# A change to a kernel

A Trainium2 kernel in Tile. Each change is traced through the code before it is run; then its result is given, and at the end why.

## The kernel

This version passes the check below.

~~~python
from collections import deque
from contextlib import ExitStack
import concourse.bass as bass
import concourse.tile as tile
from concourse import mybir
from concourse.masks import make_identity
from concourse._compat import with_exitstack
F32 = mybir.dt.float32
AF = mybir.ActivationFunctionType
ALU = mybir.AluOpType
AX = mybir.AxisListType
P = 128
GB = 4
NEG_INF = -1e30
LN_EPS = 1e-5
@with_exitstack
def tile_cross_attention_block(
    ctx: ExitStack,
    tc: tile.TileContext,
    x: bass.AP,
    c: bass.AP,
    Wq: bass.AP,
    Wk: bass.AP,
    Wv: bass.AP,
    Wo: bass.AP,
    W1: bass.AP,
    W2: bass.AP,
    bq: bass.AP,
    bk: bass.AP,
    b1: bass.AP,
    bv: bass.AP,
    bo: bass.AP,
    b2: bass.AP,
    ln1_g: bass.AP,
    ln1_b: bass.AP,
    ln2_g: bass.AP,
    ln2_b: bass.AP,
    out: bass.AP,
):
    nc = tc.nc
    B, S, D = x.shape
    assert S == P
    DFF = W1.shape[1]
    H = 16
    DK = D // H
    KC = D // P
    FC = DFF // P
    NG = B // GB
    GT = GB * P
    NS = P // 32
    HH = H // 2
    QSCALE = 1.0 / DK ** 0.5
    ctx.enter_context(tc.manual_schedule(engines={mybir.EngineType.PE}))
    const = ctx.enter_context(tc.tile_pool(name="const", bufs=1))
    loads = ctx.enter_context(tc.tile_pool(name="loads", bufs=2))
    proj = ctx.enter_context(tc.tile_pool(name="proj", bufs=2))
    soft = ctx.enter_context(tc.tile_pool(name="soft", bufs=2))
    ffn = ctx.enter_context(tc.tile_pool(name="ffn", bufs=2))
    small = ctx.enter_context(tc.tile_pool(name="small", bufs=4))
    ps_2 = ctx.enter_context(tc.tile_pool(name="ps_2", bufs=2, space=bass.MemoryType.PSUM))
    ps_1 = ctx.enter_context(tc.tile_pool(name="ps_1", bufs=4, space=bass.MemoryType.PSUM))
    def load(g):
        xg = loads.tile([P, GB, D], F32, tag="xg", name=f"xg_{g}")
        cg = loads.tile([P, GB, D], F32, tag="cg", name=f"cg_{g}")
        nc.sync.dma_start(xg, x[g * GB : (g + 1) * GB].rearrange("b p d -> p b d"))
        nc.sync.dma_start(cg, c[g * GB : (g + 1) * GB].rearrange("b p d -> p b d"))
        return xg, cg
    loaded = {0: load(0)}
    def weight(w, name):
        n = w.shape[0] // P
        t = const.tile([P, n, w.shape[1]], F32, tag=name, name=name)
        nc.scalar.dma_start(t, w.rearrange("(k p) n -> p k n", p=P))
        return t
    def column(v, name):
        t = const.tile([P, v.shape[1]], F32, tag=name, name=name)
        nc.scalar.dma_start(t, v)
        return t
    def row(v, name):
        t = const.tile([P, v.shape[1]], F32, tag=name, name=name)
        nc.scalar.dma_start(t, v.to_broadcast([P, v.shape[1]]))
        return t
    ident = const.tile([P, P], F32, tag="ident", name="ident")
    make_identity(nc, ident)
    wq = weight(Wq, "wq")
    wk = weight(Wk, "wk")
    wv = weight(Wv, "wv")
    bq_c = column(bq, "bq_c")
    bk_c = column(bk, "bk_c")
    bv_r = row(bv, "bv_r")
    wo = weight(Wo, "wo")
    bo_r = row(bo, "bo_r")
    g1_r = row(ln1_g, "g1_r")
    be1_r = row(ln1_b, "be1_r")
    w1 = weight(W1, "w1")
    b1_c = column(b1, "b1_c")
    w2 = weight(W2, "w2")
    b2_r = row(b2, "b2_r")
    g2_r = row(ln2_g, "g2_r")
    be2_r = row(ln2_b, "be2_r")
    eps = const.tile([P, 1], F32, tag="eps", name="eps")
    nc.gpsimd.memset(eps, LN_EPS)
    neg = const.tile([P, P], F32, tag="neg", name="neg")
    nc.gpsimd.memset(neg, 0.0)
    nc.gpsimd.affine_select(
        out=neg, in_=neg, compare_op=ALU.is_gt, fill=NEG_INF, base=0,
        pattern=[[-1, P]], channel_multiplier=1,
    )
    live = const.tile([P, 1], F32, tag="live", name="live")
    nc.gpsimd.memset(live, 1.0)
    nc.gpsimd.affine_select(
        out=live, in_=live, compare_op=ALU.is_gt, fill=0.0, base=0,
        pattern=[[0, 1]], channel_multiplier=1,
    )
    half4 = const.tile([P, 2, NS], F32, tag="half4", name="half4")
    half = const.tile([P, 2], F32, tag="half", name="half")
    nc.gpsimd.memset(half4, 1.0)
    for e in range(2):
        nc.gpsimd.affine_select(
            out=half4[:, e, :], in_=half4[:, e, :], compare_op=ALU.is_ge, fill=0.0,
            base=-DK * e, pattern=[[-32, NS]], channel_multiplier=1,
        )
        nc.gpsimd.affine_select(
            out=half4[:, e, :], in_=half4[:, e, :], compare_op=ALU.is_ge, fill=0.0,
            base=DK * e + DK - 1, pattern=[[32, NS]], channel_multiplier=-1,
        )
    nc.vector.tensor_reduce(half, half4, AX.X, ALU.add)
    bkh = const.tile([P, KC, 2], F32, tag="bkh", name="bkh")
    for m in range(KC):
        nc.vector.tensor_scalar(bkh[:, m, :], half, bk_c[:, m : m + 1], None, ALU.mult)
    bqs_c = const.tile([P, KC], F32, tag="bqs_c", name="bqs_c")
    nc.vector.tensor_scalar(bqs_c, bq_c, QSCALE, None, ALU.mult)
    be1b_r = const.tile([P, D], F32, tag="be1b_r", name="be1b_r")
    nc.gpsimd.tensor_tensor(be1b_r, be1_r, b2_r, ALU.add)
    vzs = []
    for i in range(2):
        vz = const.tile([P, GB, HH, 4, DK], F32, tag=f"vz{i}", name=f"vz{i}")
        nc.gpsimd.memset(vz, 0.0)
        vzs.append(vz)
    def bank(name):
        return ps_1.tile([P, 512], F32, tag="ps1", name=name)
    def pair(name):
        return ps_2.tile([P, 2, 512], F32, tag="ps2", name=name)
    states = {}
    dense = deque()
    def add(us, fn, *args):
        dense.append((us, fn, args))
    done_us = [0.0]
    def run_dense(us):
        done_us[0] -= us
        while dense and done_us[0] < 0:
            cost, fn, args = dense.popleft()
            fn(*args)
            done_us[0] += cost
        if not dense:
            done_us[0] = 0.0
    def transposed(src, dst, k, name):
        pt = bank(f"{name}_{k}")
        for b in range(GB):
            nc.tensor.transpose(
                pt[:, b * P : (b + 1) * P], src[:, b, k * P : (k + 1) * P], ident
            )
        nc.scalar.copy(dst[:, k, :], pt)
    def start_group(g):
        st = states[g] = {}
        xg, cg = loaded.pop(g)
        st["xg"], st["cg"] = xg, cg
        st["xT"] = proj.tile([P, KC, GT], F32, tag="xT", name=f"xT_{g}", bufs=1)
        st["cT"] = proj.tile([P, KC, GT], F32, tag="cT", name=f"cT_{g}", bufs=1)
        st["qT"] = proj.tile([P, KC, GT], F32, tag="qT", name=f"qT_{g}")
        st["kT"] = proj.tile([P, KC, 2, GT], F32, tag="kT", name=f"kT_{g}")
        st["vz"] = vzs[g % 2]
        st["xb"] = proj.tile([P, GB, D], F32, tag="xb", name=f"xb_{g}")
        nc.gpsimd.tensor_tensor(
            st["xb"], xg, bo_r[:, None, :].to_broadcast([P, GB, D]), ALU.add
        )
        st["t1"] = ffn.tile([P, GB, D], F32, tag="t1", name=f"t1_{g}")
    def do_transpose(g, which, k):
        st = states[g]
        transposed(st[which + "g"], st[which + "T"], k, f"pt{which}_{g}")
    def do_q(g, m):
        st = states[g]
        pq = bank(f"pq_{g}_{m}")
        for k in range(KC):
            nc.tensor.matmul(
                pq, wq[:, k, m * P : (m + 1) * P], st["xT"][:, k, :],
                start=(k == 0), stop=(k == KC - 1),
            )
        nc.scalar.activation(
            st["qT"][:, m, :], pq, AF.Identity, bias=bqs_c[:, m : m + 1], scale=QSCALE
        )
    def do_k(g, m):
        st = states[g]
        pk = bank(f"pk_{g}_{m}")
        for k in range(KC):
            nc.tensor.matmul(
                pk, wk[:, k, m * P : (m + 1) * P], st["cT"][:, k, :],
                start=(k == 0), stop=(k == KC - 1),
            )
        nc.scalar.activation(
            st["kT"][:, m, 0, :], pk, AF.Identity, bias=bkh[:, m, 0:1], scale=half[:, 0:1]
        )
        nc.vector.tensor_scalar(
            st["kT"][:, m, 1, :], pk, bk_c[:, m : m + 1], half[:, 1:2], ALU.add, ALU.mult
        )
    def do_v(g, b):
        st = states[g]
        pv = bank(f"pv_{g}_{b}")
        for k in range(KC):
            nc.tensor.matmul(
                pv[:, :D], st["cT"][:, k, b * P : (b + 1) * P], wv[:, k, :],
                start=(k == 0), stop=(k == KC - 1),
            )
        nc.vector.tensor_tensor(
            st["vz"][:, b, :, 0:4:3, :],
            pv[:, :D].rearrange("p (r e d) -> p r e d", e=2, d=DK),
            bv_r.rearrange("p (r e d) -> p r e d", e=2, d=DK),
            ALU.add,
        )
    def queue_projections(g):
        add(0.0, start_group, g)
        for k in range(KC):
            add(0.44, do_transpose, g, "x", k)
        for k in range(KC):
            add(0.44, do_transpose, g, "c", k)
        for m in range(KC):
            add(1.72, do_q, g, m)
            add(1.72, do_k, g, m)
        for b in range(GB):
            add(0.86, do_v, g, b)
    def scores(g, b):
        st = states[g]
        cols = slice(b * P, (b + 1) * P)
        sps = [pair(f"pss_{g}_{b}_{t}") for t in range(2)]
        for m in range(KC):
            for r in range(NS):
                strip = slice(32 * r, 32 * r + 32)
                nc.tensor.matmul(
                    sps[r // 2][:, r % 2, m * 256 : (m + 1) * 256].rearrange(
                        "p (e j) -> p e j", e=2
                    ),
                    st["qT"][strip, m, cols],
                    st["kT"][strip, m, :, cols],
                    start=True, stop=True,
                )
        sm = soft.tile([P, H, P], F32, tag="sm", name=f"sm_{g}_{b}")
        nmx = small.tile([P, H], F32, tag="nmx", name=f"nmx_{g}_{b}")
        for t in range(2):
            part = slice(t * HH, (t + 1) * HH)
            nc.vector.tensor_tensor(
                sm[:, part, :],
                sps[t].rearrange("p r (n j) -> p (r n) j", j=P),
                neg[:, None, :].to_broadcast([P, HH, P]),
                ALU.add,
            )
            nc.vector.tensor_reduce(
                nmx[:, part], sm[:, part, :], AX.X, ALU.max, negate=True
            )
            if t == 0:
                nc.gpsimd.tensor_tensor(
                    sm[:, part, :], sm[:, part, :],
                    nmx[:, part, None].to_broadcast([P, HH, P]), ALU.add,
                )
        part = slice(0, HH)
        nc.scalar.activation(sm[:, part, :], sm[:, part, :], AF.Exp)
        for n in range(HH, H):
            nc.scalar.activation(
                sm[:, n, :], sm[:, n, :], AF.Exp, bias=nmx[:, n : n + 1], scale=1.0
            )
        sums = small.tile([P, H], F32, tag="sums", name=f"sums_{g}_{b}")
        for t in range(2):
            part = slice(t * HH, (t + 1) * HH)
            nc.vector.tensor_reduce(sums[:, part], sm[:, part, :], AX.X, ALU.add)
        rs = small.tile([P, KC, NS, 2], F32, tag="rs", name=f"rs_{g}_{b}")
        nc.vector.reciprocal(
            rs.rearrange("p m r e -> p r m e"),
            sums.rearrange("p (r m e) -> p r m e", m=KC, e=2),
        )
        rb = soft.tile([P, H, DK], F32, tag="rb", name=f"rb_{g}_{b}")
        nc.gpsimd.tensor_scalar(
            rb,
            rs.rearrange("p m r e -> p (m r e)")[:, :, None].to_broadcast([P, H, DK]),
            live, 1.0, ALU.mult, ALU.mult,
        )
        st["sm", b], st["rb", b] = sm, rb
    def turn(g, b):
        st = states[g]
        sm = st.pop(("sm", b))
        pT = soft.tile([P, H, P], F32, tag="pT", name=f"pT_{g}_{b}")
        for t in range(2):
            pt = pair(f"ptp_{g}_{b}_{t}")
            for i in range(HH):
                nc.tensor.transpose(
                    pt[:, i // 4, (i % 4) * P : (i % 4 + 1) * P], sm[:, HH * t + i, :], ident
                )
            src = pt.rearrange("p r j -> p (r j)")
            dst = pT[:, HH * t : HH * (t + 1), :].rearrange("p h i -> p (h i)")
            nc.scalar.copy(dst, src)
        st["pT", b] = pT
    def weigh(g, b):
        st = states[g]
        pT, rb = st.pop(("pT", b)), st.pop(("rb", b))
        pr = bank(f"pr_{g}_{b}")
        for m in range(KC):
            nc.tensor.transpose(
                pr[:, m * P : (m + 1) * P],
                rb[:, m * HH : (m + 1) * HH, :].rearrange("p h d -> p (h d)"),
                ident,
            )
        rT = soft.tile([P, KC * P], F32, tag="rT", name=f"rT_{g}_{b}")
        nc.scalar.copy(rT, pr[:, : KC * P])
        pc = bank(f"pc_{g}_{b}")
        for m in range(KC):
            for e in range(2):
                for j in range(NS):
                    nc.tensor.matmul(
                        pc[32 * j : 32 * j + 32, m * P : (m + 1) * P],
                        st["vz"][:, b, 4 * m + j, 2 * e : 2 * e + 2, :].rearrange(
                            "p e d -> p (e d)"
                        ),
                        pT[:, 4 * j + 2 * m + e, :],
                        start=(e == 0), stop=(e == 1),
                    )
        cxT = soft.tile([P, KC * P], F32, tag="cxT", name=f"cxT_{g}_{b}")
        nc.vector.tensor_tensor(cxT, pc[:, : KC * P], rT, ALU.mult)
        st["cxT", b] = cxT
    def attention_out(g, b):
        st = states[g]
        cxT = st.pop(("cxT", b))
        po = bank(f"po_{g}_{b}")
        for k in range(KC):
            nc.tensor.matmul(
                po[:, :D], cxT[:, k * P : (k + 1) * P], wo[:, k, :],
                start=(k == 0), stop=(k == KC - 1),
            )
        t1 = st["t1"][:, b, :]
        nc.vector.tensor_tensor(t1, po[:, :D], st["xb"][:, b, :], ALU.add)
        stats(t1, mv_of(g)[:, 1, b, :], f"st1_{g}_{b}")
    mvs = {}
    def mv_of(g):
        if g not in mvs:
            mvs[g] = small.tile([P, 2, GB, 2], F32, tag="mv", name=f"mv_{g}")
        return mvs[g]
    def stats(t, mv, name):
        bs = small.tile([P, 6], F32, tag="bs", name=name)
        nc.vector.bn_stats(bs, t)
        nc.vector.bn_aggr(mv, bs)
    def norms(g):
        mv = mvs.pop(g)
        lo, hi = (0 if g > 0 else 1), (2 if g < NG else 1)
        sd = small.tile([P, 2, GB, 1], F32, tag="sd", name=f"sd_{g}")
        nb = small.tile([P, 2, GB, 1], F32, tag="nb", name=f"nb_{g}")
        sl = slice(lo, hi)
        nc.scalar.activation(
            sd[:, sl], mv[:, sl, :, 1:2], AF.Sqrt, bias=eps, scale=1.0
        )
        nc.vector.reciprocal(sd[:, sl], sd[:, sl])
        nc.vector.scalar_tensor_tensor(
            nb[:, sl], mv[:, sl, :, 0:1], -1.0, sd[:, sl], ALU.mult, ALU.mult
        )
        if g < NG:
            st = states[g]
            z = st["t1"]
            x1 = ffn.tile([P, GB, D], F32, tag="x1", name=f"x1_{g}", bufs=1)
            x1b = ffn.tile([P, GB, D], F32, tag="x1b", name=f"x1b_{g}")
            for b in range(GB):
                nc.scalar.activation(
                    z[:, b, :], z[:, b, :], AF.Identity,
                    bias=nb[:, 1, b, :], scale=sd[:, 1, b, :],
                )
                nc.gpsimd.tensor_tensor(z[:, b, :], z[:, b, :], g1_r, ALU.mult)
                nc.gpsimd.tensor_tensor(x1[:, b, :], z[:, b, :], be1_r, ALU.add)
            nc.gpsimd.tensor_tensor(
                x1b, z, be1b_r[:, None, :].to_broadcast([P, GB, D]), ALU.add
            )
            st["x1"], st["x1b"] = x1, x1b
            st["x1T"] = ffn.tile([P, KC, GT], F32, tag="x1T", name=f"x1T_{g}")
            st["hT"] = ffn.tile([P, FC, GT], F32, tag="hT", name=f"hT_{g}", bufs=1)
        if g > 0:
            t2 = states[g - 1]["t2"]
            for b in range(GB):
                nc.scalar.activation(
                    t2[:, b, :], t2[:, b, :], AF.Identity,
                    bias=nb[:, 0, b, :], scale=sd[:, 0, b, :],
                )
            nc.gpsimd.tensor_tensor(
                t2, t2, g2_r[:, None, :].to_broadcast([P, GB, D]), ALU.mult
            )
            nc.gpsimd.tensor_tensor(
                t2, t2, be2_r[:, None, :].to_broadcast([P, GB, D]), ALU.add
            )
            nc.gpsimd.dma_start(
                out[(g - 1) * GB : g * GB].rearrange("b p d -> p b d"), t2
            )
            del states[g - 1]
    def do_x1T(g, k):
        st = states[g]
        transposed(st["x1"], st["x1T"], k, f"ptn_{g}")
    def hidden(g, f):
        st = states[g]
        ph = bank(f"ph_{g}_{f}")
        for k in range(KC):
            nc.tensor.matmul(
                ph, w1[:, k, f * P : (f + 1) * P], st["x1T"][:, k, :],
                start=(k == 0), stop=(k == KC - 1),
            )
        nc.scalar.activation(
            st["hT"][:, f, :], ph, AF.Relu, bias=b1_c[:, f : f + 1], scale=1.0
        )
    def second(g, b):
        st = states[g]
        if b == 0:
            st["t2"] = ffn.tile([P, GB, D], F32, tag="t2", name=f"t2_{g}")
        py = bank(f"py_{g}_{b}")
        for f in range(FC):
            nc.tensor.matmul(
                py[:, :D], st["hT"][:, f, b * P : (b + 1) * P], w2[:, f, :],
                start=(f == 0), stop=(f == FC - 1),
            )
        t2 = st["t2"][:, b, :]
        nc.vector.tensor_tensor(t2, py[:, :D], st["x1b"][:, b, :], ALU.add)
        stats(t2, mv_of(g + 1)[:, 0, b, :], f"st2_{g}_{b}")
    def queue_feed_forward(g):
        for k in range(KC):
            add(0.44, do_x1T, g, k)
        for f in range(FC):
            add(1.72, hidden, g, f)
        for b in range(GB):
            add(3.45, second, g, b)
    if NG > 1:
        loaded[1] = load(1)
    queue_projections(0)
    run_dense(1e9)
    done_us[0] = 0.0
    NSEQ = B
    for s in range(NSEQ + 1):
        g, b = divmod(s, GB)
        pg, pb = divmod(s - 1, GB)
        if b == 0 and g + 1 < NG:
            queue_projections(g + 1)
        if b == 1 and g > 0:
            queue_feed_forward(g - 1)
        if s > 0:
            turn(pg, pb)
        run_dense(1.7)
        if s < NSEQ:
            scores(g, b)
        run_dense(1.7)
        if s > 0:
            weigh(pg, pb)
        run_dense(2.6)
        if s > 0:
            attention_out(pg, pb)
            if pb == GB - 1:
                norms(pg)
        if b == 1 and g + 2 < NG:
            loaded[g + 2] = load(g + 2)
        run_dense(4.3)
    run_dense(1e9)
    queue_feed_forward(NG - 1)
    run_dense(1e9)
    norms(NG)
_PLAIN = ["x", "ctx_1024", "L0_xattn_Wq", "L0_xattn_Wk", "L0_xattn_Wv", "L0_xattn_Wo", "L0_xattn_W1", "L0_xattn_W2"]
_COLUMNS = ["L0_xattn_bq", "L0_xattn_bk", "L0_xattn_b1"]
_ROWS = ["L0_xattn_bv", "L0_xattn_bo", "L0_xattn_b2", "L0_xattn_ln1_g", "L0_xattn_ln1_b", "L0_xattn_ln2_g", "L0_xattn_ln2_b"]
_OUTS = [((128, 128, 256), "float32")]
def kernel(**inputs):
    import numpy as _np
    import concourse.bacc as _bacc
    import concourse.tile as _tile
    from concourse import mybir as _mybir
    from concourse.bass_utils import run_bass_kernel_spmd as _run
    nc = _bacc.Bacc("TRN2", target_bir_lowering=False, num_devices=1)
    arrays, args = {}, []
    for name in _PLAIN + _COLUMNS + _ROWS:
        a = _np.asarray(inputs[name])
        if name in _COLUMNS:
            a = a.reshape(-1, P).T
        elif name in _ROWS:
            a = a.reshape(1, -1)
        a = _np.ascontiguousarray(a)
        arrays[f"in_{name}_dram"] = a
        args.append(nc.dram_tensor(f"in_{name}_dram", a.shape, _mybir.dt.from_np(a.dtype), kind="ExternalInput").ap())
    for i, (shape, dtype) in enumerate(_OUTS):
        dt = _mybir.dt.from_np(_np.dtype(dtype))
        args.append(nc.dram_tensor(f"out_{i}_dram", shape, dt, kind="ExternalOutput").ap())
    with _tile.TileContext(nc) as tc:
        tile_cross_attention_block(tc, *args)
    r = _run(nc, [arrays], core_ids=[0])
    got = tuple(r.results[0][f"out_{i}_dram"] for i in range(len(_OUTS)))
    return got[0]
~~~

## The check

Each version is built for the chip and then run in the instruction-level simulator with its race detector on. The run must end, and the outputs must be finite and agree with the reference within bounds. A version can fail by a data race, a semaphore race, a deadlock, NaN or inf, wrong values, a read of memory that it has not written, or a refusal by the build. The simulator fills memory that was never written with NaN and refuses most reads of bytes that still belong to an earlier tile. Tile gives a tile its slot at its first write; tiles of one tag take their slots in the order in which the code first writes them, while other ready work may be reordered; a deadlock over slots is found when the kernel is built.

## Change 1, to the kernel above

~~~diff
--- before.py
+++ after.py
@@ -50,7 +50,10 @@
     NS = P // 32
     HH = H // 2
     QSCALE = 1.0 / DK ** 0.5
-    ctx.enter_context(tc.manual_schedule(engines={mybir.EngineType.PE}))
+    ET = mybir.EngineType
+    ctx.enter_context(
+        tc.manual_schedule(engines={ET.PE, ET.DVE, ET.Activation, ET.Pool})
+    )
     const = ctx.enter_context(tc.tile_pool(name="const", bufs=1))
     loads = ctx.enter_context(tc.tile_pool(name="loads", bufs=2))
     proj = ctx.enter_context(tc.tile_pool(name="proj", bufs=2))
@@ -142,41 +145,52 @@
         return ps_2.tile([P, 2, 512], F32, tag="ps2", name=name)
     states = {}
     dense = deque()
+    later = deque()
     def add(us, fn, *args):
         dense.append((us, fn, args))
-    done_us = [0.0]
-    def run_dense(us):
-        done_us[0] -= us
-        while dense and done_us[0] < 0:
-            cost, fn, args = dense.popleft()
-            fn(*args)
-            done_us[0] += cost
-        if not dense:
-            done_us[0] = 0.0
-    def transposed(src, dst, k, name):
+    def taker(queue):
+        owed = [0.0]
+        def take(us):
+            owed[0] += us
+            while queue and owed[0] > 0:
+                cost, fn, args = queue.popleft()
+                fn(*args)
+                owed[0] -= cost
+            if not queue:
+                owed[0] = min(owed[0], 0.0)
+        return take
+    run_dense, run_later = taker(dense), taker(later)
+    def transposed(src, dst, k, name, on_act=True):
         pt = bank(f"{name}_{k}")
         for b in range(GB):
             nc.tensor.transpose(
                 pt[:, b * P : (b + 1) * P], src[:, b, k * P : (k + 1) * P], ident
             )
-        nc.scalar.copy(dst[:, k, :], pt)
+        if on_act:
+            nc.scalar.copy(dst[:, k, :], pt)
+        else:
+            nc.vector.tensor_copy(dst[:, k, :], pt)
+    def add_bo(g):
+        st = states[g]
+        nc.gpsimd.tensor_tensor(
+            st["xb"], st["xg"], bo_r[:, None, :].to_broadcast([P, GB, D]), ALU.add
+        )
     def start_group(g):
         st = states[g] = {}
-        xg, cg = loaded.pop(g)
-        st["xg"], st["cg"] = xg, cg
+        st["xg"], st["cg"] = loaded.pop(g)
         st["xT"] = proj.tile([P, KC, GT], F32, tag="xT", name=f"xT_{g}", bufs=1)
         st["cT"] = proj.tile([P, KC, GT], F32, tag="cT", name=f"cT_{g}", bufs=1)
         st["qT"] = proj.tile([P, KC, GT], F32, tag="qT", name=f"qT_{g}")
         st["kT"] = proj.tile([P, KC, 2, GT], F32, tag="kT", name=f"kT_{g}")
         st["vz"] = vzs[g % 2]
         st["xb"] = proj.tile([P, GB, D], F32, tag="xb", name=f"xb_{g}")
-        nc.gpsimd.tensor_tensor(
-            st["xb"], xg, bo_r[:, None, :].to_broadcast([P, GB, D]), ALU.add
-        )
         st["t1"] = ffn.tile([P, GB, D], F32, tag="t1", name=f"t1_{g}")
+        later.append((2.4, add_bo, (g,)))
     def do_transpose(g, which, k):
-        st = states[g]
-        transposed(st[which + "g"], st[which + "T"], k, f"pt{which}_{g}")
+        if g not in states:
+            start_group(g)
+        st = states[g]
+        transposed(st[which + "g"], st[which + "T"], k, f"pt{which}_{g}", which == "x")
     def do_q(g, m):
         st = states[g]
         pq = bank(f"pq_{g}_{m}")
@@ -216,12 +230,8 @@
             bv_r.rearrange("p (r e d) -> p r e d", e=2, d=DK),
             ALU.add,
         )
+    TURNS = [(which, k) for which in "xc" for k in range(KC)]
     def queue_projections(g):
-        add(0.0, start_group, g)
-        for k in range(KC):
-            add(0.44, do_transpose, g, "x", k)
-        for k in range(KC):
-            add(0.44, do_transpose, g, "c", k)
         for m in range(KC):
             add(1.72, do_q, g, m)
             add(1.72, do_k, g, m)
@@ -242,38 +252,42 @@
                     st["kT"][strip, m, :, cols],
                     start=True, stop=True,
                 )
-        sm = soft.tile([P, H, P], F32, tag="sm", name=f"sm_{g}_{b}")
-        nmx = small.tile([P, H], F32, tag="nmx", name=f"nmx_{g}_{b}")
+        st["sps", b] = sps
+        st["sm", b] = soft.tile([P, H, P], F32, tag="sm", name=f"sm_{g}_{b}")
+        st["nmx", b] = small.tile([P, H], F32, tag="nmx", name=f"nmx_{g}_{b}")
+    def mask(g, b, t):
+        st = states[g]
+        part = slice(t * HH, (t + 1) * HH)
+        nc.vector.tensor_tensor(
+            st["sm", b][:, part, :],
+            st["sps", b][t].rearrange("p r (n j) -> p (r n) j", j=P),
+            neg[:, None, :].to_broadcast([P, HH, P]),
+            ALU.add,
+        )
+    def maximum(g, b, t):
+        st = states[g]
+        part = slice(t * HH, (t + 1) * HH)
+        sm, nmx = st["sm", b], st["nmx", b]
+        nc.vector.tensor_reduce(nmx[:, part], sm[:, part, :], AX.X, ALU.max, negate=True)
+        nc.gpsimd.tensor_tensor(
+            sm[:, part, :], sm[:, part, :],
+            nmx[:, part, None].to_broadcast([P, HH, P]), ALU.add,
+        )
+    def exponential(g, b, t):
+        sm = states[g]["sm", b]
+        part = slice(t * HH, (t + 1) * HH)
+        nc.scalar.activation(sm[:, part, :], sm[:, part, :], AF.Exp)
+    def sums(g, b):
+        st = states[g]
+        sm = st["sm", b]
+        su = small.tile([P, H], F32, tag="su", name=f"su_{g}_{b}")
         for t in range(2):
             part = slice(t * HH, (t + 1) * HH)
-            nc.vector.tensor_tensor(
-                sm[:, part, :],
-                sps[t].rearrange("p r (n j) -> p (r n) j", j=P),
-                neg[:, None, :].to_broadcast([P, HH, P]),
-                ALU.add,
-            )
-            nc.vector.tensor_reduce(
-                nmx[:, part], sm[:, part, :], AX.X, ALU.max, negate=True
-            )
-            if t == 0:
-                nc.gpsimd.tensor_tensor(
-                    sm[:, part, :], sm[:, part, :],
-                    nmx[:, part, None].to_broadcast([P, HH, P]), ALU.add,
-                )
-        part = slice(0, HH)
-        nc.scalar.activation(sm[:, part, :], sm[:, part, :], AF.Exp)
-        for n in range(HH, H):
-            nc.scalar.activation(
-                sm[:, n, :], sm[:, n, :], AF.Exp, bias=nmx[:, n : n + 1], scale=1.0
-            )
-        sums = small.tile([P, H], F32, tag="sums", name=f"sums_{g}_{b}")
-        for t in range(2):
-            part = slice(t * HH, (t + 1) * HH)
-            nc.vector.tensor_reduce(sums[:, part], sm[:, part, :], AX.X, ALU.add)
+            nc.vector.tensor_reduce(su[:, part], sm[:, part, :], AX.X, ALU.add)
         rs = small.tile([P, KC, NS, 2], F32, tag="rs", name=f"rs_{g}_{b}")
         nc.vector.reciprocal(
             rs.rearrange("p m r e -> p r m e"),
-            sums.rearrange("p (r m e) -> p r m e", m=KC, e=2),
+            su.rearrange("p (r m e) -> p r m e", m=KC, e=2),
         )
         rb = soft.tile([P, H, DK], F32, tag="rb", name=f"rb_{g}_{b}")
         nc.gpsimd.tensor_scalar(
@@ -281,10 +295,10 @@
             rs.rearrange("p m r e -> p (m r e)")[:, :, None].to_broadcast([P, H, DK]),
             live, 1.0, ALU.mult, ALU.mult,
         )
-        st["sm", b], st["rb", b] = sm, rb
+        st["rb", b] = rb
     def turn(g, b):
         st = states[g]
-        sm = st.pop(("sm", b))
+        sm = st["sm", b]
         pT = soft.tile([P, H, P], F32, tag="pT", name=f"pT_{g}_{b}")
         for t in range(2):
             pt = pair(f"ptp_{g}_{b}_{t}")
@@ -292,9 +306,10 @@
                 nc.tensor.transpose(
                     pt[:, i // 4, (i % 4) * P : (i % 4 + 1) * P], sm[:, HH * t + i, :], ident
                 )
-            src = pt.rearrange("p r j -> p (r j)")
-            dst = pT[:, HH * t : HH * (t + 1), :].rearrange("p h i -> p (h i)")
-            nc.scalar.copy(dst, src)
+            nc.scalar.copy(
+                pT[:, HH * t : HH * (t + 1), :].rearrange("p h i -> p (h i)"),
+                pt.rearrange("p r j -> p (r j)"),
+            )
         st["pT", b] = pT
     def weigh(g, b):
         st = states[g]
@@ -320,8 +335,13 @@
                         pT[:, 4 * j + 2 * m + e, :],
                         start=(e == 0), stop=(e == 1),
                     )
+        st["pc", b], st["rT", b] = pc, rT
+    def context(g, b):
+        st = states[g]
         cxT = soft.tile([P, KC * P], F32, tag="cxT", name=f"cxT_{g}_{b}")
-        nc.vector.tensor_tensor(cxT, pc[:, : KC * P], rT, ALU.mult)
+        nc.vector.tensor_tensor(
+            cxT, st.pop(("pc", b))[:, : KC * P], st.pop(("rT", b)), ALU.mult
+        )
         st["cxT", b] = cxT
     def attention_out(g, b):
         st = states[g]
@@ -332,8 +352,11 @@
                 po[:, :D], cxT[:, k * P : (k + 1) * P], wo[:, k, :],
                 start=(k == 0), stop=(k == KC - 1),
             )
+        st["po", b] = po
+    def attention_sum(g, b):
+        st = states[g]
         t1 = st["t1"][:, b, :]
-        nc.vector.tensor_tensor(t1, po[:, :D], st["xb"][:, b, :], ALU.add)
+        nc.vector.tensor_tensor(t1, st.pop(("po", b))[:, :D], st["xb"][:, b, :], ALU.add)
         stats(t1, mv_of(g)[:, 1, b, :], f"st1_{g}_{b}")
     mvs = {}
     def mv_of(g):
@@ -344,12 +367,33 @@
         bs = small.tile([P, 6], F32, tag="bs", name=name)
         nc.vector.bn_stats(bs, t)
         nc.vector.bn_aggr(mv, bs)
+    def gain1(g, b):
+        st = states[g]
+        z = st["t1"]
+        nc.gpsimd.tensor_tensor(z[:, b, :], z[:, b, :], g1_r, ALU.mult)
+        nc.gpsimd.tensor_tensor(st["x1"][:, b, :], z[:, b, :], be1_r, ALU.add)
+    def residual1(g):
+        st = states[g]
+        nc.gpsimd.tensor_tensor(
+            st["x1b"], st["t1"], be1b_r[:, None, :].to_broadcast([P, GB, D]), ALU.add
+        )
+    def gain2(g):
+        t2 = states[g]["t2"]
+        nc.gpsimd.tensor_tensor(
+            t2, t2, g2_r[:, None, :].to_broadcast([P, GB, D]), ALU.mult
+        )
+    def store(g):
+        t2 = states[g]["t2"]
+        nc.gpsimd.tensor_tensor(
+            t2, t2, be2_r[:, None, :].to_broadcast([P, GB, D]), ALU.add
+        )
+        nc.gpsimd.dma_start(out[g * GB : (g + 1) * GB].rearrange("b p d -> p b d"), t2)
+        del states[g]
     def norms(g):
         mv = mvs.pop(g)
-        lo, hi = (0 if g > 0 else 1), (2 if g < NG else 1)
+        sl = slice(0 if g > 0 else 1, 2 if g < NG else 1)
         sd = small.tile([P, 2, GB, 1], F32, tag="sd", name=f"sd_{g}")
         nb = small.tile([P, 2, GB, 1], F32, tag="nb", name=f"nb_{g}")
-        sl = slice(lo, hi)
         nc.scalar.activation(
             sd[:, sl], mv[:, sl, :, 1:2], AF.Sqrt, bias=eps, scale=1.0
         )
@@ -359,22 +403,17 @@
         )
         if g < NG:
             st = states[g]
-            z = st["t1"]
-            x1 = ffn.tile([P, GB, D], F32, tag="x1", name=f"x1_{g}", bufs=1)
-            x1b = ffn.tile([P, GB, D], F32, tag="x1b", name=f"x1b_{g}")
+            st["x1"] = ffn.tile([P, GB, D], F32, tag="x1", name=f"x1_{g}", bufs=1)
+            st["x1b"] = ffn.tile([P, GB, D], F32, tag="x1b", name=f"x1b_{g}")
+            st["x1T"] = ffn.tile([P, KC, GT], F32, tag="x1T", name=f"x1T_{g}")
+            st["hT"] = ffn.tile([P, FC, GT], F32, tag="hT", name=f"hT_{g}", bufs=1)
             for b in range(GB):
                 nc.scalar.activation(
-                    z[:, b, :], z[:, b, :], AF.Identity,
+                    st["t1"][:, b, :], st["t1"][:, b, :], AF.Identity,
                     bias=nb[:, 1, b, :], scale=sd[:, 1, b, :],
                 )
-                nc.gpsimd.tensor_tensor(z[:, b, :], z[:, b, :], g1_r, ALU.mult)
-                nc.gpsimd.tensor_tensor(x1[:, b, :], z[:, b, :], be1_r, ALU.add)
-            nc.gpsimd.tensor_tensor(
-                x1b, z, be1b_r[:, None, :].to_broadcast([P, GB, D]), ALU.add
-            )
-            st["x1"], st["x1b"] = x1, x1b
-            st["x1T"] = ffn.tile([P, KC, GT], F32, tag="x1T", name=f"x1T_{g}")
-            st["hT"] = ffn.tile([P, FC, GT], F32, tag="hT", name=f"hT_{g}", bufs=1)
+                gain1(g, b)
+            later.append((2.4, residual1, (g,)))
         if g > 0:
             t2 = states[g - 1]["t2"]
             for b in range(GB):
@@ -382,16 +421,8 @@
                     t2[:, b, :], t2[:, b, :], AF.Identity,
                     bias=nb[:, 0, b, :], scale=sd[:, 0, b, :],
                 )
-            nc.gpsimd.tensor_tensor(
-                t2, t2, g2_r[:, None, :].to_broadcast([P, GB, D]), ALU.mult
-            )
-            nc.gpsimd.tensor_tensor(
-                t2, t2, be2_r[:, None, :].to_broadcast([P, GB, D]), ALU.add
-            )
-            nc.gpsimd.dma_start(
-                out[(g - 1) * GB : g * GB].rearrange("b p d -> p b d"), t2
-            )
-            del states[g - 1]
+            later.append((2.4, gain2, (g - 1,)))
+            later.append((2.4, store, (g - 1,)))
     def do_x1T(g, k):
         st = states[g]
         transposed(st["x1"], st["x1T"], k, f"ptn_{g}")
@@ -406,59 +437,94 @@
         nc.scalar.activation(
             st["hT"][:, f, :], ph, AF.Relu, bias=b1_c[:, f : f + 1], scale=1.0
         )
-    def second(g, b):
-        st = states[g]
-        if b == 0:
+    def second(g, b, part):
+        st = states[g]
+        if b == 0 and part == 0:
             st["t2"] = ffn.tile([P, GB, D], F32, tag="t2", name=f"t2_{g}")
-        py = bank(f"py_{g}_{b}")
-        for f in range(FC):
+        if part == 0:
+            st["py"] = bank(f"py_{g}_{b}")
+        py = st["py"]
+        for f in range(part * FC // 2, (part + 1) * FC // 2):
             nc.tensor.matmul(
                 py[:, :D], st["hT"][:, f, b * P : (b + 1) * P], w2[:, f, :],
                 start=(f == 0), stop=(f == FC - 1),
             )
-        t2 = st["t2"][:, b, :]
-        nc.vector.tensor_tensor(t2, py[:, :D], st["x1b"][:, b, :], ALU.add)
-        stats(t2, mv_of(g + 1)[:, 0, b, :], f"st2_{g}_{b}")
-    def queue_feed_forward(g):
+        if part == 1:
+            t2 = st["t2"][:, b, :]
+            nc.vector.tensor_tensor(t2, py[:, :D], st["x1b"][:, b, :], ALU.add)
+            stats(t2, mv_of(g + 1)[:, 0, b, :], f"st2_{g}_{b}")
+    def queue_feed_forward(g, turned):
         for k in range(KC):
             add(0.44, do_x1T, g, k)
         for f in range(FC):
             add(1.72, hidden, g, f)
         for b in range(GB):
-            add(3.45, second, g, b)
-    if NG > 1:
-        loaded[1] = load(1)
+            for part in range(2):
+                add(1.73, second, g, b, part)
+                if turned < NG and b >= 2:
+                    add(0.44, do_transpose, turned, *TURNS[2 * b - 4 + part])
+    for g in range(min(2, NG)):
+        if g not in loaded:
+            loaded[g] = load(g)
+    for which, k in TURNS:
+        do_transpose(0, which, k)
     queue_projections(0)
-    run_dense(1e9)
-    done_us[0] = 0.0
-    NSEQ = B
-    for s in range(NSEQ + 1):
+    run_dense(1e6)
+    run_later(1e6)
+    for which, k in TURNS:
+        if NG > 1:
+            add(0.44, do_transpose, 1, which, k)
+    for s in range(B + 1):
         g, b = divmod(s, GB)
-        pg, pb = divmod(s - 1, GB)
+        now, prev = (g, b), divmod(s - 1, GB)
+        live_now, live_prev = s < B, s > 0
         if b == 0 and g + 1 < NG:
             queue_projections(g + 1)
         if b == 1 and g > 0:
-            queue_feed_forward(g - 1)
-        if s > 0:
-            turn(pg, pb)
-        run_dense(1.7)
-        if s < NSEQ:
-            scores(g, b)
-        run_dense(1.7)
-        if s > 0:
-            weigh(pg, pb)
-        run_dense(2.6)
-        if s > 0:
-            attention_out(pg, pb)
-            if pb == GB - 1:
-                norms(pg)
+            queue_feed_forward(g - 1, g + 2)
+        if b == 1 and g == 0:
+            for which, k in TURNS:
+                if NG > 2:
+                    add(0.44, do_transpose, 2, which, k)
         if b == 1 and g + 2 < NG:
             loaded[g + 2] = load(g + 2)
-        run_dense(4.3)
-    run_dense(1e9)
-    queue_feed_forward(NG - 1)
-    run_dense(1e9)
+        if live_prev:
+            turn(*prev)
+            sums(*prev)
+        run_dense(1.7)
+        if live_now:
+            scores(*now)
+            mask(*now, 0)
+            maximum(*now, 0)
+        run_dense(1.7)
+        if live_prev:
+            weigh(*prev)
+        if live_now:
+            mask(*now, 1)
+        if live_prev:
+            context(*prev)
+        if live_now:
+            maximum(*now, 1)
+        run_dense(1.7)
+        if live_prev:
+            attention_out(*prev)
+        if live_now:
+            exponential(*now, 0)
+        if live_prev:
+            attention_sum(*prev)
+        run_dense(2.6)
+        if live_now:
+            exponential(*now, 1)
+        if live_prev and prev[1] == GB - 1:
+            norms(prev[0])
+        run_later(5.0)
+        run_dense(2.6)
+    run_dense(1e6)
+    run_later(1e6)
+    queue_feed_forward(NG - 1, NG)
+    run_dense(1e6)
     norms(NG)
+    run_later(1e6)
 _PLAIN = ["x", "ctx_1024", "L0_xattn_Wq", "L0_xattn_Wk", "L0_xattn_Wv", "L0_xattn_Wo", "L0_xattn_W1", "L0_xattn_W2"]
 _COLUMNS = ["L0_xattn_bq", "L0_xattn_bk", "L0_xattn_b1"]
 _ROWS = ["L0_xattn_bv", "L0_xattn_bo", "L0_xattn_b2", "L0_xattn_ln1_g", "L0_xattn_ln1_b", "L0_xattn_ln2_g", "L0_xattn_ln2_b"]
~~~

### Trace

1. The hunks in order.
- `manual_schedule` now covers PE, DVE, Activation and Pool, not PE alone.
- `taker` replaces `run_dense`. A second queue `later` holds Pool work.
- `transposed` may evacuate on DVE. `add_bo` (writes tag `xb`) moves from `start_group` into `later`. `start_group` is now called by the first `do_transpose` of a group.
- `queue_projections` loses its transposes.
- `scores` is split into `scores`, `mask`, `maximum`, `exponential` and `sums` (tags `sm`, `nmx`, `su`, `rs`, `rb`). Both halves are now subtracted on Pool.
- `weigh`/`context` and `attention_out`/`attention_sum` are split, with `pc` and `po` (tag `ps1`) kept in `st`.
- `norms` hands `residual1`, `gain2` and `store` to `later`.
- `second` is cut into two halves over one `py` bank. `queue_feed_forward` adds transposes of a later group.
- The main loop is reordered, and group 2's transposes are queued at `s == 1`.

2. Sizes: `_OUTS` gives B = 128, so NG = 32. D = 256 gives KC = 2. PSUM is 2 slots of 2 banks plus 4 slots of 1 bank, 8 in all, unchanged. No SBUF tag grows; `su` replaces `sums` at the same shape.

3. Operands: `maximum` on Pool takes `sm` and `nmx`, both SBUF, so the rule that GpSimd cannot touch PSUM holds. `nc.vector.tensor_copy(dst[:, k, :], pt)` reads PSUM on DVE into SBUF, which is allowed. The mask has one PSUM input and `neg` in SBUF. Legal.

4. Softmax names: can `exponential(now, t)` see an unsubtracted half? `maximum(now, t)` is issued earlier for the same half and Tile tracks the access. Exp without bias is right, since Pool has added the negated maximum to both halves. `sums(*prev)` reads `sm` one trip later and writes `rb` before `weigh(*prev)` reads it. These close on the call order in the loop.

5. `ps2` order: `turn` writes two pairs and Activation copies them; then `scores` writes two pairs, and `mask` 0 and 1 read them. `scores` needs the `turn` copies, issued before it. The next `turn` needs both masks, issued in the preceding trip. No cycle there.

6. `ps1` order: `pc` is held from `weigh` to `context` with no dense work between, while `mask(*now, 1)` runs on DVE. `po` is held from `attention_out` to `attention_sum`, with none between either. `py` spans two queue items, so at most a `pr`, `pc` or `po` and a few transposes come in between, each evacuated by an instruction issued soon after. With four slots the older evacuations always precede the newer writes in code order.

7. The prologue: `do_transpose(0, ...)` calls `start_group(0)`, which appends `add_bo(0)`. `run_dense(1e6)` drains the projections and `run_later(1e6)` emits `add_bo(0)`, the first write of `xb_0`. Four transposes of group 1 are then queued.

8. Trip s = 0 by hand. `queue_projections(1)` puts 4 × 1.72 + 4 × 0.86 behind the four transposes. First `run_dense(1.7)`: 1.70, 1.26, 0.82, 0.38, −0.06, so all four go and `start_group(1)` appends `add_bo(1)`. Next 1.7: 1.64 runs one projection, leaving −0.08. Next 1.7: one more, −0.10. Then 2.6: two more, −0.94. Then 2.6: 1.66 runs `do_v` twice, −0.06. `run_later(5.0)` comes before that last call and emits `add_bo(1)`: `xb_1` takes the second slot of tag `xb`. The empty queue resets `owed` to 0.

9. Trip s = 1. `b == 1 and g == 0` queues four transposes of group 2, and `load(2)` is issued. The dense queue holds `do_v(1,2)`, `do_v(1,3)` and those four. First `run_dense(1.7)`: 1.64, 0.78, −0.08, so both `do_v` go. Second 1.7: 1.62, 1.18, 0.74, 0.30, −0.14, so all four transposes go. The first calls `start_group(2)`, which runs `later.append((2.4, add_bo, (g,)))`. At the end of the same trip `run_later(5.0)` has 5.0 > 0 and emits `add_bo(2)`.

10. Question: has `xb_2` a slot at that point? Tag `xb` is in `proj` with `bufs=2`, and both slots belong to `xb_0` and `xb_1`. `xb_0` is read by `attention_sum(0, b)`, for b = 0 at s = 1, up to b = 3 at s = 4. So `xb_2` can be written only after `attention_sum(0, 3)` on DVE, issued in trip 4.

11. Could Pool do something else meanwhile? Pool is now in `engines={ET.PE, ET.DVE, ET.Activation, ET.Pool}`, so its instructions keep code order. `add_bo(2)` stands in Pool's order before everything Pool receives from s = 2 on, including the subtractions in `maximum(0, 2, t)` and `maximum(0, 3, t)`, and the `rb` of `sums(0, 2)` and `sums(0, 3)`.

12. Does `attention_sum(0, 3)` need those? It reads `po_0_3`, from `cxT_0_3`, from `pT_0_3` and `rT_0_3`, from `sm_0_3` and `rb_0_3`. `exponential(0, 3, t)` follows Pool's subtraction in `maximum(0, 3, t)`; `rb_0_3` is written by Pool. All of that is queued behind `add_bo(2)`. The circle is `add_bo(2)` → release of `xb_0` → `attention_sum(0, 3)` → Pool work of trips 3 and 4 → `add_bo(2)`.

13. Does some line break the circle? In the kernel before, `start_group(2)` was queued at s = 4 and Pool was not under the manual order, so Pool could bypass a blocked `xb` write. Now neither holds. Only `xT` and `cT` carry `bufs=1`; `xb` has no larger count, and no condition holds back `add_bo`. The input load is no help: `xg_0` was released after its transposes and `add_bo(0)`; the slot alone blocks.

14. Remaining: `qT_2`, `kT_2` and `vz` for group 2 are first written by projections queued at s = 4. `scores(0, 3)` was issued at s = 3, and q/k items ahead of `do_v(2, ...)` leave `weigh(0, 3)` earlier in PE order. `store` deletes `states[g]` only after `gain2`, in queue order. Nothing else surfaces.

15. Weighing: the circle in steps 9–12 is fixed by the code's counts, independent of engine timing, and concerns slots. The builder's slot allocation should find it before any simulation. The forecast is a deadlock, at the third `xb` tile.

Verdict before the run: it deadlocks (chance of passing: 4 in 100).

### Result

The version deadlocked.

~~~text
DeadlockException: Deadlock detected!
Tile xg_4_1225 (needed by I-1227, InstDMACopy from kernel.py::68) is waiting for a slot of tag 'xg' of pool 'loads' (bufs=2); all of that tag's slots are held by xg_2_297, xg_3_713.
Tile cg_5_1738 (needed by I-1740, InstDMACopy from kernel.py::69) is waiting for a slot of tag 'cg' of pool 'loads' (bufs=2); all of that tag's slots are held by cg_3_714, cg_4_1226.
Tile xb_2_356 (needed by I-419, InstTensorTensor from kernel.py::175) is waiting for a slot of tag 'xb' of pool 'proj' (bufs=2); all of that tag's slots are held by xb_0_159, xb_1_224.
If the tiles on a line above must be live at the same time, raise bufs= for their tag or give some of them another tag.
  line 552, in kernel: with _tile.TileContext(nc) as tc:
~~~

## Trying a fix

Steps 10 to 12 found this fault. The message's `xb_2` waits for `xb_0` and `xb_1` at `bufs=2`; `xg_2`, kept for the blocked `add_bo(2)`, holds up `xg_4`. A third slot for tag `xb` keeps the early start and the Pool order.

~~~diff
--- before.py
+++ after.py
@@ -184,5 +184,5 @@
         st["kT"] = proj.tile([P, KC, 2, GT], F32, tag="kT", name=f"kT_{g}")
         st["vz"] = vzs[g % 2]
-        st["xb"] = proj.tile([P, GB, D], F32, tag="xb", name=f"xb_{g}")
+        st["xb"] = proj.tile([P, GB, D], F32, tag="xb", name=f"xb_{g}", bufs=3)
         st["t1"] = ffn.tile([P, GB, D], F32, tag="t1", name=f"t1_{g}")
         later.append((2.4, add_bo, (g,)))
~~~

At s = 1, `xb_2` takes the free third slot. Later, group g + 2 starts no earlier than trip 4g + 3, while `xb` of group g - 1 is last read in trip 4g, so three slots suffice. The cost is 4 KiB per partition; with a likely FC of 8 the total comes to about 201 KiB of roughly 208. Another circle hidden by this one, or a space refusal, is the remaining risk; the other tags' reuse orders appear sound. Chance of passing: 86 in 100.

The patched version passed the check.

The run confirms that a third `xb` slot removes the deadlock, and that no second fault showed in the check; the patched version was not run on a chip. It is a cure: Pool's order and the early start of group 2 both stay. The price is one more `xb` buffer. The 8 for `FC` is a guess, since `DFF` is not printed. The bound of trip 4g + 3 rests on it too, but the transposes of group g + 2 are queued only in trip 4g + 1, which is already after the last read in trip 4g. With two slots, emitting every `add_bo(g)` from g = 2 on after `attention_sum(g - 2, 3)` would be another place to mend.

## Why change 1 failed

The deciding rule joins two facts: a tile takes its slot at its first write, as the check's text says, and an engine under `manual_schedule` keeps code order. A blocked first write therefore holds back all later work of that engine, even the work that would free the slot. Before the change, `manual_schedule` covered PE alone, so ready Pool work could pass a blocked `xb` write.

On a chip. The build stops while the instructions are being ordered, so no program exists and nothing reaches a chip.

The trace in hindsight. The forecast was right, and by the real cause. Steps 9 to 12 decided it: the budget recount in step 9 holds, so `add_bo(2)` is emitted three trips before `attention_sum(0, 3)`. One statement is false, and it does not touch the conclusion. Step 13 says "Only `xT` and `cT` carry `bufs=1`"; `x1` and `hT` carry it too. The failing run settles that the build finds the cycle, but not the PSUM orders of steps 5 and 6. The patched version leaves those lines alone, and it passed the check.

To carry over. When an engine is put under manual order, or a tile's first write on such an engine is moved to an earlier trip, count the tag's slots at the trip of that write. Check whether the old tile's last reader needs later work on that same engine.
